# A change to a kernel

A Trainium2 kernel in raw Bass. Each change is traced through the code before it is run; then its result is given, and at the end why.

## The kernel

This version passes the check below. Parts that the changes do not touch are left out, as marked.

~~~python
from contextlib import ExitStack, contextmanager
import numpy as np
import concourse.bass as bass
from concourse import mybir
F32 = mybir.dt.float32
F32R = mybir.dt.float32r
I32 = mybir.dt.int32
U32 = mybir.dt.uint32
ALU = mybir.AluOpType
ACT = mybir.ActivationFunctionType
AX = mybir.AxisListType
P = 128
HI, LO = 0, 1
PASSES = ((HI, HI), (HI, LO), (LO, HI))
NEG = 1.0e30
class Turn:
# ... lines 17 to 22 left out
    def before(self):
# ... lines 24 to 30 left out
def semaphores(nc, phase):
    used = []
    def sem(name):
        used.append(nc.alloc_semaphore(name=f"{phase}_{name}"))
        return used[-1]
    yield sem
    nc.clear_and_free_semaphores(used)
    nc.all_engine_barrier()
class Fills:
# ... lines 40 to 54 left out
    def before(self, turn, kinds=None):
        def number(which):
# ... lines 57 to 65 left out
    def until(self, turn, fill, kinds=None):
# ... lines 67 to 69 left out
    def bank(self, turn, fill):
        base = self.before(Turn(1) if turn.reg is not None else turn)
# ... lines 72 to 76 left out
def window_attention(nc, B, T, x, Wq, bq, Wk, bk, Wv, bv, Wo, bo, x1, h2T, blanks, rest, copies):
    C = x.shape[2]
    KC = C // P
    WIN, D = 64, 32
# ... lines 81 to 98 left out
    TAIL = [[("O", 0), ("A", 0), ("M", 0)], [("O", 1), ("M", 1)], [("M", 2)]]
# ... lines 100 to 104 left out
    with ExitStack() as stack:
        def sb(name, shape, dt=F32):
            return stack.enter_context(nc.sbuf_tensor(f"w_{name}", shape, dt))
        sem = stack.enter_context(semaphores(nc, "w"))
# ... lines 109 to 115 left out
        ident = sb("ident", [P, P])
# ... lines 117 to 135 left out
        R = blanks.shape[1]
# ... lines 137 to 146 left out
        w_in = [sem(f"w_in{n}") for n in range(4)]
        w_hi, w_lo, b_in = sem("w_hi"), sem("w_lo"), sem("b_in")
        ident_done, power_ready, zeroed = sem("ident"), sem("power"), sem("zeroed")
# ... lines 150 to 179 left out
        with nc.Block() as block:
            loop = TURNS - 2
            @block.sync
            def _(sp):
# ... lines 184 to 202 left out
                def load_w(n, what):
                    if what == "kv":
                        for src, (j, e) in kv_src:
                            at = staged(n, 2 * KC)[:, j * KC:(j + 1) * KC, e * kv:(e + 1) * kv]
                            sp.dma_start(at, src).then_inc(w_in[n % ROOMS], 16)
                    else:
                        sp.dma_start(staged(n, half), what[0][0][0]).then_inc(w_in[n % ROOMS], 16)
# ... lines 210 to 217 left out
                sp.dma_start(bos[:], bo.rearrange("(a n) -> a n", a=1).to_broadcast([T, C])).then_inc(b_in, 16)
                for n, what in enumerate(plan[ROOMS:], ROOMS):
                    sp.wait_ge(w_lo, n - ROOMS + 1)
                    load_w(n, what)
                def store_x1(turn, s, at, f):
# ... lines 223 to 226 left out
                    sp.dma_start(x1[bass.ds(n, 1)].rearrange("a t c -> (a t) c"), xr[:, s, :]).then_inc(x1_out[s], 16)
# ... lines 228 to 266 left out
            def _(pool):
                make_identity(pool, ident[:], ident_done)
                pool.wait_ge(power_ready, 1)
                def factors(turn, s, mv, rs, nb, mv_ready, ve_ready, pw_ready, rs_ready):
# ... lines 271 to 273 left out
                    pool.tensor_scalar(rs[:, par, :], mv[:, par, 1:2], EPS, None, ALU.add).then_inc(ve_ready, 1)
# ... lines 275 to 285 left out
                def add_bias(turn, s):
                    pool.wait_ge(xr_in[s], turn.count(16, 16))
                    pool.nop(nofuse=True)
                    pool.tensor_tensor(xr[:, s, :], xr[:, s, :], bos[:], ALU.add).then_inc(biased, 1)
                def normalise(turn, s):
                    for u in range(2):
                        pool.wait_ge(inv_ready, turn.count(8, 2 * s + u + 1))
                        pool.nop(nofuse=True)
                        pool.tensor_tensor(probs[0:T, u], probs[0:T, u],
                                           inv[:, u, :].unsqueeze(2).to_broadcast([T, HEADS // 2, WIN]),
                                           ALU.mult).then_inc(normed, 1)
# ... lines 297 to 350 left out
            def _(act):
# ... lines 352 to 355 left out
                def fill(turn, f):
                    b = ps_f[fills.bank(turn, f)]
                    act.wait_ge(fill_ready, fills.until(turn, f))
                    if f[0] == "V":
                        src = b[0:WIN, 0:TB * KT].rearrange("p (b t) -> p b t", b=TB)[:, :, 0:WIN]
                        for e in range(2):
                            last = act.activation(vt[:, 0, :, e, :], src, ACT.Identity, bias=bvs[0:WIN, :])
                        last.then_inc(fill_hi, 1)
                        return
                    if f[0] == "M" and f[1] % 2 and not (turn.reg is None and turn.at == 0):
                        act.wait_ge(h2_out[((f[1] - 3) % TB) // 2], turn.count(16, 0) if f[1] == 3 else turn.count(16, -16))
                    if f[0] == "K":
                        for j in range(4):
                            last = act.activation(kd[D * j:D * (j + 1), HI, :, :, WIN * j:WIN * (j + 1)], both_windows(b, j),
                                                  ACT.Identity, bias=bks[D * j:D * (j + 1), :])
                        last.then_inc(fill_hi, 1)
                        return
                    for src, hi, lo, bias in places(f, b):
                        if bias is None:
                            last = act.activation(hi, src, ACT.Copy)
                        else:
                            last = act.activation(hi, src, ACT.Identity, bias=bias)
                    last.then_inc(fill_hi, 1)
# ... lines 379 to 433 left out
                def split(n, what):
                    arrivals = sum(len(kv_src) if plan[m] == "kv" else 1 for m in range(n % ROOMS, n + 1, ROOMS))
                    act.wait_ge(w_in[n % ROOMS], 16 * arrivals)
                    if what == "kv":
                        act.activation(wk[:, HI], staged(n, 2 * KC)[:, 0:KC], ACT.Copy)
                        act.activation(wv[:, HI], staged(n, 2 * KC)[:, KC:2 * KC], ACT.Copy).then_inc(w_hi, 1)
                    else:
                        act.activation(what[1][HI], staged(n, half), ACT.Copy).then_inc(w_hi, 1)
# ... lines 442 to 464 left out
            def _(dve):
# ... lines 466 to 470 left out
                def split(n, what):
                    dve.wait_ge(w_hi, n + 1)
                    if what == "kv":
                        dve.tensor_tensor(wk[:, LO], staged(n, 2 * KC)[:, 0:KC], wk[:, HI].bitcast(F32), ALU.subtract)
                        dve.tensor_tensor(wv[:, LO], staged(n, 2 * KC)[:, KC:2 * KC], wv[:, HI].bitcast(F32),
                                          ALU.subtract).then_inc(w_lo, 1)
                    else:
                        dve.tensor_tensor(what[1][LO], staged(n, half), what[1][HI].bitcast(F32), ALU.subtract) \
                            .then_inc(w_lo, 1)
# ... lines 480 to 489 left out
                def fill(turn, f):
                    b = ps_f[fills.bank(turn, f)]
                    dve.wait_ge(fill_hi, fills.until(turn, f, HALVED))
                    if f[0] == "M":
                        dve.wait_ge(fill_done, fills.until(turn, f) - 1)
                        dve.nop(nofuse=True)
                        dve.memset(mark[:], 0.0).then_inc(fill_done, 1)
                        return
                    if f[0] == "V":
                        src = b[0:WIN, 0:TB * KT].rearrange("p (b t) -> p b t", b=TB)[:, :, WIN // 2:WIN // 2 + WIN]
                        for e in range(2):
                            last = dve.tensor_scalar(vt[:, 1, :, e, :], src, bvs[0:WIN, :], None, ALU.add)
                        last.then_inc(fill_done, 1)
                        return
                    for src, hi, lo, bias in places(f, b):
                        if bias is None:
                            last = dve.tensor_tensor(lo, src, hi.bitcast(F32), ALU.subtract)
                        else:
                            last = dve.scalar_tensor_tensor(out=lo, in0=src, scalar=bias, in1=hi.bitcast(F32),
                                                            op0=ALU.add, op1=ALU.subtract)
                    last.then_inc(fill_done, 1)
# ... lines 511 to 517 left out
                def less_top(turn, s):
                    for u in range(2):
# ... lines 520 to 526 left out
                        dve.tensor_tensor(probs[0:T, u], scores,
                                          top[:, u, :].unsqueeze(2).to_broadcast([T, HEADS // 2, WIN]),
                                          ALU.subtract).then_inc(less_ready, 1)
                def totals(turn, s, u):
                    n = turn.count(8, 2 * s + u + 1)
                    dve.wait_ge(exp_ready, n)
                    dve.tensor_reduce(total[:, u, :], probs[0:T, u], AX.X, ALU.add).then_inc(total_ready, 1)
# ... lines 534 to 579 left out
                dve.wait_ge(w_lo, len(plan))
# ... lines 581 to 587 left out
            def _(pe):
# ... lines 589 to 593 left out
                def fill(turn, f):
# ... lines 595 to 608 left out
                    elif kind in "KV":
                        w = wk if kind == "K" else wv
                        if kind == "K":
                            pe.wait_ge(fill_done, fills.until(turn, ("N", TB - 1)))
# ... lines 613 to 624 left out
                    elif kind == "A":
                        at, s = back(turn, n, 1)
                        pe.wait_ge(pT_lo, at.count(8, 2 * s + 2))
                        if s == 0:
                            pe.wait_ge(fill_done, fills.until(at, ("W", 1)))
                        rows = out[:, 0:KC * T].rearrange("p (c t) -> p c t", c=KC)
# ... lines 631 to 635 left out
                    else:
# ... lines 637 to 639 left out
                        if turn.reg is None and (turn.at, n) == (0, 2):
                            pe.wait_ge(w_lo, len(plan))
# ... lines 642 to 644 left out
                def scores(turn, s):
                    if s == 0:
                        pe.wait_ge(fill_done, fills.until(turn.before(), ("Q", KC - 1)))
# ... lines 648 to 676 left out
                pe.wait_ge(w_lo, KQ_PLAN)
# ... lines 678 to 682 left out
                turn_of(Turn(TURNS - 1))
                for s, fs in enumerate(TAIL):
                    if s == 0:
# ... lines 686 to 692 stand in the diff
    CD = ctx.shape[2]
    CC = CD // P
    G = 4
    H = 2 * G
    E = wg.shape[1]
    EPS = 1e-5
    R = result.shape[1]
    MEAN, RSTD, GATE = range(C, C + 3)
    HALVES = 2
    SE = S + S % 2
    CHUNKS = [(k, min(P, SE - k)) for k in range(0, SE, P)]
# ... lines 704 to 709 left out
    NB = HALVES * B
    STEPS = NB * G
    TILES = B * T // P
# ... lines 713 to 716 left out
    def last_batch(tile):
        half, k = divmod(tile, TILES)
        return B * half + (P * (k + 1) - 1) // T
# ... lines 720 to 737 left out
        out += [("R", t, 0) for t in tiles_at(i - 1)] + [("L", t, 0) for t in tiles_at(i - 3)]
# ... lines 739 to 741 left out
    def after(i):
        return [("L", t, 0) for t in tiles_at(i - 3)] + [("R", t, 0) for t in tiles_at(i - 1)]
# ... lines 744 to 762 left out
    TAIL = range(STEPS, STEPS + 7)
# ... lines 764 to 779 left out
    PIECES = {"k": G, "v": CC, "q": KC, "o": H // 2}
# ... lines 781 to 805 left out
    with ExitStack() as stack:
        def sb(name, shape, dt=F32):
            return stack.enter_context(nc.sbuf_tensor(f"x_{name}", shape, dt))
        sem = stack.enter_context(semaphores(nc, "x"))
# ... lines 810 to 813 left out
        ident = sb("ident", [P, P])
# ... lines 815 to 818 left out
        logits = room[:, C:C + TILES * E].rearrange("p (t e) -> p t e", e=E)
# ... lines 820 to 828 left out
        mraw = sb("mraw", [T, S], mdt)
        mrow = sb("mrow", [T, 2, SE])
        top = sb("top", [T, 4])
# ... lines 832 to 838 stand in the diff
        weight_of = sb("weight_of", [P, E])
        def bank(name):
            return stack.enter_context(nc.psum_tensor(f"x_{name}", [P, 512], F32))
# ... lines 842 to 846 left out
        w_in = {(kind, n): sem(f"w_in_{kind}{n}") for kind in PIECES for n in range(PIECES[kind])}
        w_hi, w_lo = sem("w_hi"), sem("w_lo")
# ... lines 849 to 857 left out
        pT_hi, pT_lo, pv_ready, o_hi, o_lo = sem("pT_hi"), sem("pT_lo"), sem("pv"), sem("o_hi"), sem("o_lo")
# ... lines 859 to 861 left out
        stored = [sem(f"stored{n}") for n in range(2)]
# ... lines 863 to 870 left out
        def weight_source(piece):
# ... lines 872 to 878 left out
            rows = half * H * D + 2 * n * D
# ... lines 880 to 882 left out
        def source(f, b):
# ... lines 884 to 886 left out
            if kind == "V":
                rows = CHUNKS[n][1]
# ... lines 889 to 894 left out
        with nc.Block() as block:
            @block.sync
            def _(sp):
                def load_w(piece):
                    kind, half, n = piece
                    sp.dma_start(weight(piece)[LO].bitcast(F32), weight_source(piece)).then_inc(w_in[kind, n], 16)
                def load_ctx(b):
# ... lines 902 to 906 left out
                    sp.dma_start(ctxn[0:S - whole, NKC - 1, :], ctx[b, whole:S, :]).then_inc(ctx_in, 16)
                def load_mask(b):
                    if b:
                        sp.wait_ge(mrow_ready, b)
                    sp.dma_start(mraw[:], mask[b % B:b % B + 1, :].to_broadcast([T, S])).then_inc(mask_in, 16)
# ... lines 912 to 920 left out
                def load_x(quad):
                    if quad:
                        sp.wait_ge(fill_ready, until(("Q", quad - 1, H - 1)))
                    t = quad * T4 % (B * T)
# ... lines 925 to 934 stand in the diff
                    if tile < TILES:
                        sp.wait_ge(rows_added, tile + 1)
                        sp.dma_start(tile_rows(mid, tile), sums[:, tile % 2, 0:C]).then_inc(stored[tile % 2], 16)
# ... lines 938 to 944 stand in the diff
                load_ctx(0)
                load_x(0)
                for p in FIRST_SPLITS[1]:
# ... lines 948 to 958 left out
                for b in range(NB):
# ... lines 960 to 963 left out
                    if b == B - 4:
                        sp.wait_ge(fill_ready, until(("Q", B // QUAD - 1, H - 1)))
# ... lines 966 to 991 left out
                    if b == B:
                        sp.dma_start(wgs, wg.rearrange("(c p) e -> p c e", p=P)).then_inc(wg_in, 16)
                    if b in TILE_OF and TILE_OF[b] >= TILES:
                        load_base(TILE_OF[b])
                store(TILE_OF[NB - 2])
# ... lines 997 to 1004 stand in the diff
                pool.wait_ge(power_ready, 1)
                def rstd(t):
                    var = sums[:, t % 2, RSTD:RSTD + 1]
                    pool.wait_ge(mv_ready, t + 1)
                    pool.tensor_scalar(var, var, EPS, None, ALU.add).then_inc(ve_ready, 1)
                    pool.wait_ge(ve_ready, t + 1)
                    pool.tensor_tensor(var, var, power[:], ALU.pow).then_inc(rs_ready, 1)
                for i in range(STEPS):
# ... lines 1013 to 1018 left out
                    for h in range(2):
# ... lines 1020 to 1022 left out
                        pool.tensor_scalar(probs[0:T, m, 0:SE], probs[0:T, m, 0:SE], inv[:, m:m + 1], None,
                                           ALU.mult).then_inc(normed, 1)
# ... lines 1025 to 1030 left out
            def _(act):
                def split(piece):
                    kind, half, n = piece
                    hi, lo = weight(piece)
                    act.wait_ge(w_in[kind, n], 16 * (half + 1))
                    act.activation(hi, lo.bitcast(F32), ACT.Copy).then_inc(w_hi, 1)
                def split_x(quad, c):
                    act.wait_ge(x_in, 16 * (quad + 1))
                    act.activation(xT[:, HI, c], xT[:, LO, c].bitcast(F32), ACT.Copy).then_inc(x_hi, 1)
                def gate_weights(t):
                    act.wait_ge(less_ready, t + 1)
                    act.activation(weight_of[:], logits[:, t, :], ACT.Exp, bias=less[:, 1:2], scale=1.0,
                                   accum_out=sums[:, t % 2, GATE:GATE + 1]).then_inc(weights_ready, 1)
                def fill(f):
                    if f[0] == "L":
                        return
                    act.wait_ge(fill_ready, until(f))
                    if f[0] == "R":
                        act.activation(hT, ps_f[bank_of(f)][:].rearrange("p (c t) -> p c t", c=KC), ACT.Copy) \
                            .then_inc(hT_ready, 1)
                        return
                    if f[0] == "C" and f[1] >= 2 and f[2] == 0:
                        act.wait_ge(ctx_out[f[1] % 2], 16 * (f[1] // 2))
                    src, dst = source(f, ps_f[bank_of(f)])
                    act.activation(dst[HI], src, ACT.Copy).then_inc(fill_hi, 1)
                def probsT(i):
                    for h in range(2):
# ... lines 1058 to 1060 left out
                        act.activation(pT[:, HI, :, h * T:(h + 1) * T],
                                       ps_t[h][:, 0:NKC * T].rearrange("p (c t) -> p c t", c=NKC),
                                       ACT.Copy).then_inc(pT_hi, 1)
                def out(i):
                    b, g = divmod(i, G)
                    act.wait_ge(pv_ready, i + 1)
                    rows = ps_o[:, 0:T2].rearrange("p (h t) -> p h t", h=2)
                    for t0, t1, at in pieces_of(b):
                        last = act.activation(oT[:, HI, 2 * g:2 * g + 2, at:at + t1 - t0], rows[:, :, t0:t1], ACT.Copy)
                    last.then_inc(o_hi, 1)
# ... lines 1071 to 1090 left out
                for i in range(STEPS):
# ... lines 1092 to 1104 left out
                    for p in splits_at(i):
                        split(p)
                    for t in tiles_at(i - 4):
# ... lines 1108 to 1120 stand in the diff
                dve.memset(power[:], -0.5).then_inc(power_ready, 1)
                dve.memset(mrow[:, :, S:SE], -NEG)
                dve.memset(probs[0:T, :, SE:WIDE], 0.0).then_inc(padded, 1)
                def split(piece):
                    hi, lo = weight(piece)
                    dve.wait_ge(w_hi, SPLIT_NO[piece] + 1)
                    dve.tensor_tensor(lo, lo.bitcast(F32), hi.bitcast(F32), ALU.subtract).then_inc(w_lo, 1)
                def split_x(quad, c):
                    dve.wait_ge(x_hi, KC * quad + c + 1)
                    dve.tensor_tensor(xT[:, LO, c], xT[:, LO, c].bitcast(F32), xT[:, HI, c].bitcast(F32),
                                      ALU.subtract).then_inc(x_lo, 1)
# ... lines 1132 to 1137 left out
                def normal(t):
# ... lines 1139 to 1142 left out
                    dve.tensor_scalar(hn, row[:, 0:C], row[:, MEAN:MEAN + 1], row[:, RSTD:RSTD + 1],
                                      ALU.subtract, ALU.mult).then_inc(hn_ready, 1)
                def keep_logits(t):
# ... lines 1146 to 1148 left out
                    dve.tensor_copy(logits[:, t, :], ps_f[bank_of(("L", t, 0))][:, 0:E]).then_inc(logit_kept, 1)
                    dve.wait_ge(logit_kept, t + 1)
                    dve.tensor_reduce(less[:, 0:1], logits[:, t, :], AX.X, ALU.max).then_inc(top_ready, 1)
                    dve.wait_ge(top_ready, t + 1)
                    dve.tensor_scalar(less[:, 1:2], less[:, 0:1], -1.0, None, ALU.mult).then_inc(less_ready, 1)
# ... lines 1154 to 1157 left out
                def fill(f):
                    if f[0] == "R":
                        return
                    if f[0] == "L":
                        keep_logits(f[1])
                        return
                    src, dst = source(f, ps_f[bank_of(f)])
                    dve.wait_ge(fill_hi, halved(f))
                    dve.tensor_tensor(dst[LO], src, dst[HI].bitcast(F32), ALU.subtract).then_inc(fill_done, 1)
                def add(tile):
# ... lines 1168 to 1187 left out
                def probsT(i):
                    for h in range(2):
                        dve.wait_ge(pT_hi, 2 * i + h + 1)
                        dve.tensor_tensor(pT[:, LO, :, h * T:(h + 1) * T],
                                          ps_t[h][:, 0:NKC * T].rearrange("p (c t) -> p c t", c=NKC),
                                          pT[:, HI, :, h * T:(h + 1) * T].bitcast(F32), ALU.subtract).then_inc(pT_lo, 1)
                def out(i):
                    b, g = divmod(i, G)
                    dve.wait_ge(o_hi, i + 1)
                    rows = ps_o[:, 0:T2].rearrange("p (h t) -> p h t", h=2)
                    for t0, t1, at in pieces_of(b):
                        last = dve.tensor_tensor(oT[:, LO, 2 * g:2 * g + 2, at:at + t1 - t0], rows[:, :, t0:t1],
                                                 oT[:, HI, 2 * g:2 * g + 2, at:at + t1 - t0].bitcast(F32), ALU.subtract)
                    last.then_inc(o_lo, 1)
# ... lines 1202 to 1224 left out
                for i in range(STEPS):
# ... lines 1226 to 1248 left out
                    for p in splits_at(i):
                        split(p)
                    for t in tiles_at(i - 4):
# ... lines 1252 to 1257 stand in the diff
                    for t in tiles_at(i - 1):
# ... lines 1259 to 1266 stand in the diff
            @block.tensor
            def _(pe):
                pe.wait_ge(ident_done, 2)
                seen = [0]
                def weights(kind, half, piece=None):
                    n = split_all(kind, half) if piece is None else SPLIT_NO[kind, half, piece] + 1
                    if seen[0] < n:
                        pe.wait_ge(w_lo, n)
# ... lines 1275 to 1279 left out
                def fill(f):
# ... lines 1281 to 1314 left out
                    elif kind == "V":
                        weights("v", at // B)
                        k, rows = CHUNKS[n]
                        last = product(out[0:rows, 0:G * D], [(ctxT[:, at % 2, a, c, k:k + rows], wv[:, b_, c, :])
                                                              for c in range(CC) for a, b_ in PASSES])
                    else:
                        for c in range(KC):
# ... lines 1322 to 1324 left out
                            for a, b_ in PASSES:
                                last = pe.matmul(out[:, 0:T4], wq[:, a, c, n * D:(n + 1) * D], xT[:, b_, c, :],
                                                 start=c == 0 and (a, b_) == PASSES[0],
                                                 stop=c == KC - 1 and (a, b_) == PASSES[-1])
                    last.then_inc(fill_ready, 1)
# ... lines 1330 to 1336 stand in the diff
                    for h in range(h0, h1):
                        for a, b_ in PASSES:
                            last = pe.matmul(ps_r[:], oT[:, a, h, slot:slot + P], wo[:, b_, h, :],
                                             start=h == 0 and (a, b_) == PASSES[0],
                                             stop=h == H - 1 and (a, b_) == PASSES[-1])
                    if h1 == H:
                        last.then_inc(rows_ready, 1)
                def scores(i):
# ... lines 1345 to 1347 left out
                    for h in range(2):
# ... lines 1349 to 1353 left out
                        product(ps_s[h][0:T, 0:SE], [(qT[:, a, 2 * g + h, t:t + T], kT[:, b_, g, :])
                                                     for a, b_ in PASSES]).then_inc(scores_ready, 1)
# ... lines 1356 to 1365 left out
                def pv(i):
                    b, g = divmod(i, G)
                    if g == 0:
                        pe.wait_ge(fill_done, halved(("V", b, NKC - 1)))
                    pe.wait_ge(pT_lo, 2 * i + 2)
                    if i:
                        pe.wait_ge(o_lo, i)
                    product(ps_o[:, 0:T2], [(v[0:rows, a, v_slot(b, c), g * D:(g + 1) * D], pT[0:rows, b_, c, :])
                                            for c, (_, rows) in enumerate(CHUNKS) for a, b_ in PASSES]).then_inc(pv_ready, 1)
# ... lines 1375 to 1377 left out
                for i in range(STEPS):
# ... lines 1379 to 1387 left out
                    if i >= 1:
                        probsT(i - 1)
                    for f in behind_transposes(i):
# ... lines 1391 to 1403 stand in the diff
    KC = C // P
    E = W.shape[0]
# ... lines 1406 to 1413 stand in the diff
        def bank(name):
# ... lines 1415 to 1421 stand in the diff
        rT = sb("rT", [P, 2, 2, KC, P], F32R)
        y = sb("y", [P, Y, C])
        ident = sb("ident", [P, P])
# ... lines 1425 to 1431 stand in the diff
        chosen = sb("chosen", [P, TILES, E], BF16)
# ... lines 1433 to 1462 stand in the diff
        rows_in = [sem(f"rows_in{n}") for n in range(U)]
        out_done = [sem(f"out_done{n}") for n in range(Y)]
        h_ready, rT_ready, rT_hi, rT_lo = sem("h_ready"), sem("rT_ready"), sem("rT_hi"), sem("rT_lo")
        y_ps, y_biased, y_ready = sem("y_ps"), sem("y_biased"), sem("y_ready")
        def transposed(u, a):
            e, o = divmod(u, KC)
            return wT[:, a, :, e, o * P:(o + 1) * P]
        def w_bank(u):
            return ps_w[u % 4][:].rearrange("p (c t) -> p c t", c=KC)
        with nc.Block() as block:
            @block.sync
# ... lines 1474 to 1488 stand in the diff
                pool.affine_select(out=lower[:], in_=ones[:], compare_op=ALU.is_gt, fill=0.0, base=0,
                                   pattern=[[1, P]], channel_multiplier=-1).then_inc(tri_done, 1)
                make_identity(pool, ident[:], const_done)
                pool.iota(lane[:], pattern=[[1, P]], base=0, channel_multiplier=0,
# ... lines 1493 to 1499 left out
                pool.iota(spare[:], pattern=[[0, (SLOTS + Y - 1) // Y], [P, Y]], base=N + P, channel_multiplier=1,
                          allow_small_or_imprecise_dtypes=True).then_inc(iota_done, 1)
                pool.iota(steps[:].rearrange("p t e -> p (t e)"), pattern=[[1, SLOTS], [0, E]], base=0,
                          channel_multiplier=0, allow_small_or_imprecise_dtypes=True).then_inc(iota_done, 1)
                def gather(k):
# ... lines 1505 to 1510 stand in the diff
                for k in range(SLOTS):
                    pool.wait_ge(y_ready, k + 1)
                    pool.indirect_dma_start(out=out, out_offset=bass.IndirectOffsetOnAxis(ap=index[:, k:k + 1], axis=0),
                                            in_=y[:, k % Y, :], in_offset=None).then_inc(out_done[k % Y], 16)
                    if k + U < SLOTS:
                        gather(k + U)
                for n in range(Y):
                    pool.wait_ge(out_done[n], 16 * len(range(n, SLOTS, Y)))
            @block.scalar
            def _(act):
# ... lines 1521 to 1526 stand in the diff
                        act.wait_ge(y_ps, k - 1)
                    act.activation(rT[:, k % 2, HI], ps_t[k % 2][:].rearrange("p (c t) -> p c t", c=KC), ACT.Copy) \
                        .then_inc(rT_hi, 1)
            @block.vector
            def _(dve):
                count = [0]
                def link(ins):
                    count[0] += 1
                    ins.then_inc(chain, 1)
                    dve.wait_ge(chain, count[0])
                def over_e(a):
# ... lines 1538 to 1550 stand in the diff
                        .then_inc(w_lo, 1)
                link(dve.tensor_reduce(best[:], logits, AX.X, ALU.max))
                link(dve.tensor_tensor(like[:], logits, over_e(best[:]), ALU.is_equal))
                dve.wait_ge(iota_done, 1)
                link(dve.scalar_tensor_tensor(out=places[:], in0=like[:], scalar=-float(E), in1=order[:],
                                              op0=ALU.mult, op1=ALU.add))
                link(dve.tensor_reduce(best[:], places[:], AX.X, ALU.min))
                dve.tensor_tensor(chosen[:], places[:], over_e(best[:]), ALU.is_equal).then_inc(chosen_ready, 1)
# ... lines 1559 to 1572 stand in the diff
                link(dve.tensor_tensor(places[:], places[:], each, ALU.subtract))
                link(dve.scalar_tensor_tensor(out=places[:], in0=over_t(first, TILES), scalar=float(P),
                                              in1=places[:], op0=ALU.mult, op1=ALU.add))
                link(dve.tensor_tensor(places[:], places[:], like[:], ALU.mult))
                link(dve.tensor_reduce(best[:], places[:], AX.X, ALU.add))
                in_tile, of_tile = slotf[:, 0], slotf[:, 1]
# ... lines 1579 to 1589 stand in the diff
                for t in range(TILES):
                    dve.tensor_scalar(at_lane[:, t, :], lane[:], in_tile[:, t:t + 1], None, ALU.is_equal) \
                        .then_inc(lanes_ready, 1)
                dve.wait_ge(iota_done, 7)
                link(dve.tensor_tensor(ends[:], steps[:], over_t(past, SLOTS), ALU.is_ge))
# ... lines 1595 to 1598 left out
                a, b_ = ps_i[:, 0:SLOTS], ps_i[:, SLOTS:2 * SLOTS]
                dve.scalar_tensor_tensor(out=found[:, 0, :], in0=a, scalar=0.0, in1=spare[:, 0:SLOTS],
                                         op0=ALU.is_equal, op1=ALU.mult)
                dve.tensor_scalar(found[:, 1, :], a, float(P), -float(P), ALU.mult, ALU.add)
                link(dve.tensor_copy(found[:, 2, :], b_))
# ... lines 1604 to 1610 stand in the diff
                    if k >= 2:
                        dve.wait_ge(rT_ready, k - 1)
                    dve.tensor_scalar(h[:, k % 2, :], rows[:, k % U, 0:C], rows[:, k % U, MEAN:MEAN + 1],
                                      rows[:, k % U, RSTD:RSTD + 1], ALU.subtract, ALU.mult).then_inc(h_ready, 1)
                def copy_rT(k):
                    dve.wait_ge(rT_hi, k + 1)
                    dve.tensor_tensor(rT[:, k % 2, LO], ps_t[k % 2][:].rearrange("p (c t) -> p c t", c=KC),
                                      rT[:, k % 2, HI].bitcast(F32), ALU.subtract).then_inc(rT_lo, 1)
                def finish(k):
                    e = dve.value_load(owner[0:1, k:k + 1], min_val=0, max_val=E - 1)
                    dve.wait_ge(y_ps, k + 1)
                    if k >= Y:
                        dve.wait_ge(out_done[k % Y], 16 * (k // Y))
# ... lines 1624 to 1627 left out
                    dve.scalar_tensor_tensor(out=y[:, k % Y, :], in0=y[:, k % Y, :], scalar=rows[:, k % U, GATE:GATE + 1],
                                             in1=rows[:, k % U, 0:C], op0=ALU.mult, op1=ALU.add).then_inc(y_ready, 1)
# ... lines 1630 to 1634 left out
                for k in range(SLOTS):
                    if k + 2 < SLOTS:
                        normal(k + 2)
                    if k + 1 < SLOTS:
                        copy_rT(k + 1)
                    finish(k)
# ... lines 1641 to 1651 stand in the diff
                choice = chosen[:].rearrange("p t e -> p (t e)")
# ... lines 1653 to 1670 stand in the diff
                        last = pe.transpose(ps_t[k % 2][:, c * P:(c + 1) * P], h[:, k % 2, c * P:(c + 1) * P], ident[:])
                    last.then_inc(rT_ready, 1)
                def product(k):
                    e = pe.value_load(owner[0:1, k:k + 1], min_val=0, max_val=E - 1)
# ... lines 1675 to 1689 left out
def decoder_block(nc, x, ctx_1024, mask, attn_Wq, attn_bq, attn_Wk, attn_bk, attn_Wv, attn_bv, attn_Wo, attn_bo,
                  xattn_Wq, xattn_Wk, xattn_Wv, xattn_Wo, ffn_wg, ffn_W, ffn_b, out):
    B, T, C = x.shape
    S = ctx_1024.shape[1]
    E = ffn_W.shape[0]
    N = B * T
    def scratch(name, shape):
        return nc.dram_tensor(name, shape, F32, kind="Internal").ap()
    x1 = scratch("x1", [B, T, C])
    h2T = scratch("h2T", [C // P, P, N])
    x1_half = scratch("x1_half", [B, T, C])
    x2r = scratch("x2r", [out.shape[0], C + 3])
    own, copies = [], []
    for name, w in (("wq", xattn_Wq), ("wk", xattn_Wk), ("wv", xattn_Wv), ("wo", xattn_Wo)):
        own.append(scratch(f"own_{name}", list(w.shape)))
# ... lines 1705 to 1714 stand in the diff
_OUTS = [((32 * 112 + 4 * P, 512), 'float32')]
def kernel(**inputs):
    import numpy as _np
# ... lines 1718 to 1732 left out
    B, T, C = inputs['x'].shape
    return got[0][:B * T].reshape(B, T, C)
~~~

## The check

Each version is built for the chip and then run in the instruction-level simulator with its race detector on. The run must end, and the outputs must be finite and agree with the reference within bounds. A version can fail by a data race, a semaphore race, a deadlock, NaN or inf, wrong values, a read of memory that it has not written, or a refusal by the build. The simulator fills memory that was never written with NaN and refuses most reads of bytes that still belong to an earlier tile.

## Change 1, to the kernel above

~~~diff
--- before.py
+++ after.py
@@ -686,7 +686,7 @@
                         probsT(Turn(TURNS - 1), TB - 1)
                     for f in fs:
                         fill(Turn(TURNS), f)
-def cross_attention(nc, B, T, S, h2T, ctx, mask, Wq, Wk, Wv, Wo, wg, base, mid, result, room):
+def cross_attention(nc, B, T, S, h2T, ctx, mask, Wq, Wk, Wv, Wo, wg, base, mid, result, room, sums, kept):
     D = 128
     C = h2T.shape[0] * P
     KC = C // P
@@ -832,7 +832,6 @@
         bias = sb("bias", [T, 4])
         total = sb("total", [T, 4])
         inv = sb("inv", [T, 4])
-        sums = sb("sums", [P, 2, R])
         power = sb("power", [P, 1])
         st = sb("st", [P, 6])
         less = sb("less", [P, 2])
@@ -925,10 +924,12 @@
                     sp.dma_start(xT[:, LO].bitcast(F32), h2T[:, :, t:t + T4].rearrange("c p t -> p c t")) \
                         .then_inc(x_in, 16)
                 def load_base(tile):
-                    if tile >= 2:
+                    if 2 <= tile < TILES + 2:
                         sp.wait_ge(stored[tile % 2], 16 * (tile // 2))
                     if tile >= TILES:
                         sp.wait_ge(stored[tile % 2], 16 * ((tile - TILES) // 2 + 1))
+                    if tile >= TILES + 2:
+                        sp.wait_ge(kept[tile % 2], 16 * ((tile - TILES) // 2))
                     sp.dma_start(sums[:, tile % 2, 0:C], tile_rows(base if tile < TILES else mid, tile)) \
                         .then_inc(base_in[tile % 2], 16)
                 def store(tile):
@@ -938,7 +939,7 @@
                     else:
                         t = tile - TILES
                         sp.wait_ge(gate_ready, t + 1)
-                        sp.dma_start(result[t * P:(t + 1) * P, :], sums[:, tile % 2, :]).then_inc(stored[tile % 2], 16)
+                        sp.dma_start(result[t * P:(t + 1) * P, :], sums[:, tile % 2, :]).then_inc(kept[tile % 2], 16)
                 for p in FIRST_SPLITS[0]:
                     load_w(p)
                 sp.wait_ge(padded, 1)
@@ -997,8 +998,6 @@
                 load_base(TILE_OF[NB])
                 store(TILE_OF[NB - 1])
                 store(TILE_OF[NB])
-                for n in range(2):
-                    sp.wait_ge(stored[n], 16 * HALVES * TILES // 2)
             @block.gpsimd
             def _(pool):
                 make_identity(pool, ident[:], ident_done)
@@ -1108,13 +1107,12 @@
                         gate_weights(t)
                 out(STEPS - 2)
                 probsT(STEPS - 1)
+                out(STEPS - 1)
                 for i in TAIL:
                     for f in after(i):
                         fill(f)
                     for t in tiles_at(i - 4):
                         gate_weights(t)
-                    if i == STEPS:
-                        out(STEPS - 1)
             @block.vector
             def _(dve):
                 dve.memset(ctxn[96:P, NKC - 1, :], 0.0).then_inc(padded, 1)
@@ -1252,6 +1250,7 @@
                         gate(t)
                 out(STEPS - 2)
                 probsT(STEPS - 1)
+                out(STEPS - 1)
                 for i in TAIL:
                     for f in after(i):
                         fill(f)
@@ -1259,8 +1258,6 @@
                         normal(t)
                     for t in tiles_at(i - 4):
                         gate(t)
-                    if i == STEPS:
-                        out(STEPS - 1)
                     for t in tiles_at(i):
                         add(TILES + t)
                         stats(t)
@@ -1330,7 +1327,7 @@
                 def rows(tile, h0, h1):
                     if h0 == 0:
                         weights("o", tile // TILES)
-                        pe.wait_ge(o_lo, G * (last_batch(tile) + 1))
+                        pe.wait_ge(o_lo, G * (last_batch(tile) + 1) if tile < HALVES * TILES - 1 else STEPS - 2)
                         if tile:
                             pe.wait_ge(rows_added, tile)
                     slot = tile * P % RING
@@ -1391,13 +1388,18 @@
                         fill(f)
                 pv(STEPS - 2)
                 probsT(STEPS - 1)
-                for i in TAIL:
+                rows(HALVES * TILES - 1, 0, 4)
+                pv(STEPS - 1)
+                for f in after(STEPS):
+                    fill(f)
+                pe.wait_ge(o_lo, STEPS - 1)
+                rows(HALVES * TILES - 1, 4, 6)
+                pe.wait_ge(o_lo, STEPS)
+                rows(HALVES * TILES - 1, 6, H)
+                for i in TAIL[1:]:
                     for f in after(i):
                         fill(f)
-                    if i == STEPS:
-                        pv(STEPS - 1)
-                        rows(HALVES * TILES - 1, 0, H)
-def expert_ffn(nc, B, T, C, x2r, logits, W, b, out):
+def expert_ffn(nc, B, T, C, x2r, kept, logits, W, b, out):
     N = B * T
     R = x2r.shape[1]
     MEAN, RSTD, GATE = range(C, C + 3)
@@ -1406,8 +1408,10 @@
     TILES = N // P
     SLOTS = TILES + E - 1
     BF16 = mybir.dt.bfloat16
-    U = 8
+    U = 7
     Y = 4
+    WN = 6
+    POOLED = 10
     with ExitStack() as stack:
         def sb(name, shape, dt=F32):
             return stack.enter_context(nc.sbuf_tensor(f"m_{name}", shape, dt))
@@ -1415,7 +1419,7 @@
             return stack.enter_context(nc.psum_tensor(f"m_{name}", [P, 512], F32))
         sem = stack.enter_context(semaphores(nc, "m"))
         wT = sb("wT", [P, 2, KC, E, C], F32R)
-        wn = sb("wn", [P, 4, C])
+        wn = sb("wn", [P, WN, C])
         bias = sb("bias", [P, E, C])
         rows = sb("rows", [P, U, R])
         h = sb("h", [P, 2, C])
@@ -1425,7 +1429,9 @@
         owner = sb("owner", [P, SLOTS], I32)
         index = sb("index", [P, SLOTS], U32)
         order = sb("order", [P, TILES, E])
-        before = sb("before", [P, TILES, E])
+        before = sb("before", [P, E, TILES])
+        summed = sb("summed", [P, E, TILES])
+        resets = sb("resets", [P, E, TILES])
         like = sb("like", [P, TILES, E])
         places = sb("places", [P, TILES, E])
         best = sb("best", [P, TILES])
@@ -1433,30 +1439,34 @@
         slotf = sb("slotf", [P, 2, TILES])
         number = sb("number", [P, 2, 1, E])
         start = sb("start", [P, E])
+        ones_e = sb("ones_e", [P, E])
         ownerf = sb("ownerf", [P, SLOTS])
         steps = sb("steps", [P, SLOTS, E])
         ends = sb("ends", [P, SLOTS, E])
         lower = sb("lower", [P, P], BF16)
         ones = sb("ones", [P, P], BF16)
-        lane = sb("lane", [P, P])
-        kinds = sb("kinds", [P, SLOTS])
-        tile1 = sb("tile1", [P, TILES])
+        lane = sb("lane", [P, P], BF16)
+        kinds = sb("kinds", [P, SLOTS], BF16)
+        tile1 = sb("tile1", [P, TILES], BF16)
+        of_tile_b = sb("of_tile_b", [P, TILES], BF16)
         own = sb("own", [P, 1])
         spare = sb("spare", [P, (SLOTS + Y - 1) // Y * Y])
-        found = sb("found", [P, 4, SLOTS])
         at_lane = y[:].rearrange("p a c -> p (a c)").bitcast(BF16)[:, 0:TILES * P].rearrange("p (t s) -> p t s", t=TILES)
+        found = y[:].rearrange("p a c -> p (a c)")[:, TILES * P // 2:TILES * P // 2 + 3 * SLOTS] \
+            .rearrange("p (a k) -> p a k", a=3)
         at_tile = h[:].rearrange("p a c -> p (a c)").bitcast(BF16)[:, 0:TILES * 2 * SLOTS] \
             .rearrange("p (t a k) -> p t a k", t=TILES, a=2)
-        assert TILES * P <= 2 * Y * C and TILES * 2 * SLOTS <= 4 * C
+        assert TILES * P // 2 + 3 * SLOTS <= Y * C and TILES * 2 * SLOTS <= 4 * C
         ps_t = [bank(f"t{n}") for n in range(2)]
         ps_y = [bank(f"y{n}") for n in range(2)]
         ps_r = [bank(f"r{n}") for n in range(2)]
         ps_i = bank("i")
         ps_w = ps_t + ps_y
         UNITS = E * KC
+        resets_done = sem("resets_done")
         const_done, tri_done, iota_done = sem("const"), sem("tri"), sem("iota")
-        w_in = [sem(f"w_in{n}") for n in range(4)]
-        w_ready, w_hi, w_lo = sem("w_ready"), sem("w_hi"), sem("w_lo")
+        w_in = [sem(f"w_in{n}") for n in range(WN)]
+        w_ready, w_hi, w_raw, w_pooled, w_lo = sem("w_ready"), sem("w_hi"), sem("w_raw"), sem("w_pooled"), sem("w_lo")
         chain, chosen_ready, ranked = sem("chain"), sem("chosen"), sem("ranked")
         lanes_ready, inverted, index_ready, owner_ready = sem("lanes"), sem("inverted"), sem("index"), sem("owner")
         bias_in = sem("bias_in")
@@ -1474,15 +1484,18 @@
             def _(sp):
                 for u in range(UNITS):
                     e, o = divmod(u, KC)
-                    if u >= 4:
-                        sp.wait_ge(w_ready, u - 3)
-                    sp.dma_start(wn[:, u % 4, :], W[e, o * P:(o + 1) * P, :]).then_inc(w_in[u % 4], 16)
+                    if u >= WN:
+                        sp.wait_ge(w_ready, u - WN + 1)
+                    sp.dma_start(wn[:, u % WN, :], W[e, o * P:(o + 1) * P, :]).then_inc(w_in[u % WN], 16)
                 sp.dma_start(bias[:].rearrange("p e o -> p (e o)"),
                              b.rearrange("e o -> (e o)").rearrange("(a n) -> a n", a=1)
                              .to_broadcast([P, E * C])).then_inc(bias_in, 16)
             @block.gpsimd
             def _(pool):
                 pool.memset(ones[:], 1.0).then_inc(tri_done, 1)
+                pool.memset(resets[:, :, 1:TILES], 1.0)
+                pool.memset(resets[:, :, 0:1], 0.0).then_inc(resets_done, 1)
+                pool.memset(ones_e[:], 1.0).then_inc(resets_done, 1)
                 pool.iota(order[:].rearrange("p t e -> p (t e)"), pattern=[[0, TILES], [1, E]], base=0,
                           channel_multiplier=0, allow_small_or_imprecise_dtypes=True).then_inc(iota_done, 1)
                 pool.wait_ge(tri_done, 1)
@@ -1505,6 +1518,12 @@
                     pool.indirect_dma_start(out=rows[:, k % U, :], out_offset=None, in_=x2r,
                                             in_offset=bass.IndirectOffsetOnAxis(ap=index[:, k:k + 1], axis=0)) \
                         .then_inc(rows_in[k % U], 16)
+                for u in range(POOLED):
+                    pool.wait_ge(w_raw, u + 1)
+                    pool.tensor_tensor(transposed(u, LO), transposed(u, LO).bitcast(F32), transposed(u, HI).bitcast(F32),
+                                       ALU.subtract).then_inc(w_pooled, 1)
+                for n in range(2):
+                    pool.wait_ge(kept[n], 16 * len(range(n, TILES, 2)))
                 pool.wait_ge(index_ready, 1)
                 for k in range(U):
                     gather(k)
@@ -1521,6 +1540,8 @@
                 for u in range(UNITS):
                     act.wait_ge(w_ready, u + 1)
                     act.activation(transposed(u, HI), w_bank(u), ACT.Copy).then_inc(w_hi, 1)
+                    if u < POOLED:
+                        act.activation(transposed(u, LO).bitcast(F32), w_bank(u), ACT.Copy).then_inc(w_raw, 1)
                 for k in range(SLOTS):
                     act.wait_ge(rT_ready, k + 1)
                     if k >= 2:
@@ -1538,13 +1559,6 @@
                     return a.unsqueeze(2).to_broadcast([P, a.shape[1], E])
                 def over_t(a, n):
                     return a.unsqueeze(1).to_broadcast([P, n, E])
-                def running_sum(a, b_, n):
-                    d = 1
-                    while d < n:
-                        dve.tensor_copy(b_[:, 0:d], a[:, 0:d])
-                        link(dve.tensor_tensor(b_[:, d:n], a[:, d:n], a[:, 0:n - d], ALU.add))
-                        a, b_, d = b_, a, 2 * d
-                    return a
                 def low_w(u):
                     dve.wait_ge(w_hi, u + 1)
                     dve.tensor_tensor(transposed(u, LO), w_bank(u), transposed(u, HI).bitcast(F32), ALU.subtract) \
@@ -1559,14 +1573,17 @@
                 link(dve.tensor_tensor(like[:], places[:], over_e(best[:]), ALU.is_equal))
                 dve.wait_ge(ranked, 1)
                 inside, each = (ps_r[k][:, 0:TILES * E].rearrange("p (t e) -> p t e", e=E) for k in range(2))
-                link(dve.tensor_copy(before[:], each))
-                upto = running_sum(before[:], order[:], TILES)
+                link(dve.tensor_copy(before[:], each.rearrange("p t e -> p e t")))
+                dve.wait_ge(resets_done, 2)
+                link(dve.tensor_tensor_scan(summed[:].rearrange("p e t -> p (e t)"), resets[:].rearrange("p e t -> p (e t)"),
+                                            before[:].rearrange("p e t -> p (e t)"), 0.0, ALU.mult, ALU.add))
+                upto = summed[:].rearrange("p e t -> p t e")
                 tiles = number[:, 0].rearrange("p a e -> p (a e)")
                 link(dve.tensor_scalar(tiles, upto[:, TILES - 1, :], 1.0 / P, 0.5 - 0.5 / P, ALU.mult, ALU.add))
                 link(dve.tensor_scalar(tiles, tiles, 8388608.0, None, ALU.add))
                 link(dve.tensor_scalar(tiles, tiles, -8388608.0, None, ALU.add))
-                link(dve.tensor_copy(start[:], tiles))
-                past = running_sum(start[:], number[:, 1].rearrange("p a e -> p (a e)"), E)
+                link(dve.tensor_tensor_scan(start[:], ones_e[:], tiles, 0.0, ALU.mult, ALU.add))
+                past = start[:]
                 first = ownerf[:, 0:E]
                 dve.tensor_tensor(first, past, tiles, ALU.subtract)
                 link(dve.tensor_tensor(places[:], inside, upto, ALU.add))
@@ -1579,11 +1596,12 @@
                 link(dve.tensor_scalar(of_tile, best[:], 1.0 / P, 0.5 / P - 0.5, ALU.mult, ALU.add))
                 link(dve.tensor_scalar(of_tile, of_tile, 12582912.0, None, ALU.add))
                 link(dve.tensor_scalar(of_tile, of_tile, -12582912.0, None, ALU.add))
+                dve.tensor_copy(of_tile_b[:], of_tile)
                 link(dve.scalar_tensor_tensor(out=in_tile, in0=of_tile, scalar=-float(P), in1=best[:],
                                               op0=ALU.mult, op1=ALU.add))
                 dve.wait_ge(iota_done, 6)
                 link(dve.tensor_tensor(at_tile[:, :, 1, :], kinds[:].unsqueeze(1).to_broadcast([P, TILES, SLOTS]),
-                                       of_tile.unsqueeze(2).to_broadcast([P, TILES, SLOTS]), ALU.is_equal))
+                                       of_tile_b[:].unsqueeze(2).to_broadcast([P, TILES, SLOTS]), ALU.is_equal))
                 dve.tensor_tensor(at_tile[:, :, 0, :], at_tile[:, :, 1, :],
                                   tile1[:].unsqueeze(2).to_broadcast([P, TILES, SLOTS]), ALU.mult)
                 link(dve.tensor_scalar(at_tile[:, :, 1, :], at_tile[:, :, 1, :], own[:, 0:1], None, ALU.mult))
@@ -1604,7 +1622,7 @@
                 link(dve.tensor_tensor(found[:, 0, :], found[:, 0, :], found[:, 1, :], ALU.add))
                 link(dve.tensor_tensor(found[:, 0, :], found[:, 0, :], found[:, 2, :], ALU.add))
                 dve.tensor_copy(index[:], found[:, 0, :]).then_inc(index_ready, 1)
-                for u in range(UNITS):
+                for u in range(POOLED, UNITS):
                     low_w(u)
                 def normal(k):
                     dve.wait_ge(rows_in[k % U], 16 * (k // U + 1))
@@ -1641,11 +1659,13 @@
             @block.tensor
             def _(pe):
                 def transpose_w(u):
-                    pe.wait_ge(w_in[u % 4], 16 * (u // 4 + 1))
-                    if u >= 4:
-                        pe.wait_ge(w_lo, u - 3)
+                    pe.wait_ge(w_in[u % WN], 16 * (u // WN + 1))
+                    if 4 <= u < POOLED + 4:
+                        pe.wait_ge(w_raw, u - 3)
+                    elif u >= 4:
+                        pe.wait_ge(w_lo, u - POOLED - 3)
                     for c in range(KC):
-                        last = pe.transpose(ps_w[u % 4][:, c * P:(c + 1) * P], wn[:, u % 4, c * P:(c + 1) * P], ident[:])
+                        last = pe.transpose(ps_w[u % 4][:, c * P:(c + 1) * P], wn[:, u % WN, c * P:(c + 1) * P], ident[:])
                     last.then_inc(w_ready, 1)
                 pe.wait_ge(tri_done, 2)
                 pe.wait_ge(chosen_ready, 1)
@@ -1653,18 +1673,20 @@
                 pe.matmul(ps_r[0][:, 0:TILES * E], lower[:], choice, start=True, stop=True)
                 pe.matmul(ps_r[1][:, 0:TILES * E], ones[:], choice, start=True, stop=True).then_inc(ranked, 1)
                 pe.wait_ge(const_done, 2)
-                for u in range(4):
+                for u in range(POOLED + 4):
                     transpose_w(u)
                 for t in range(TILES):
                     pe.wait_ge(lanes_ready, t + 1)
                     last = pe.matmul(ps_i[:, 0:2 * SLOTS], at_lane[:, t, :], at_tile[:, t].rearrange("p a k -> p (a k)"),
                                      start=t == 0, stop=t == TILES - 1)
                 last.then_inc(inverted, 1)
-                for u in range(4, UNITS):
+                for u in range(POOLED + 4, UNITS):
                     transpose_w(u)
                 def transpose(k):
                     pe.wait_ge(h_ready, k + 1)
-                    pe.wait_ge(w_lo, UNITS)
+                    if k == 0:
+                        pe.wait_ge(w_lo, UNITS - POOLED)
+                        pe.wait_ge(w_pooled, POOLED)
                     if k >= 2:
                         pe.wait_ge(rT_lo, k - 1)
                     for c in range(KC):
@@ -1705,10 +1727,12 @@
         copies.append((own[-1], w))
     window_attention(nc, B, T, x, attn_Wq, attn_bq, attn_Wk, attn_bk, attn_Wv, attn_bv, attn_Wo, attn_bo, x1, h2T,
                      x2r[N:], out[N:], copies)
-    with nc.sbuf_tensor("room", [P, C + N // P * E + C // P * E], F32) as room:
-        cross_attention(nc, B, T, S, h2T, ctx_1024, mask, *own, ffn_wg, x1, x1_half, x2r, room)
+    with nc.sbuf_tensor("room", [P, C + N // P * E + C // P * E], F32) as room, \
+            nc.sbuf_tensor("sums", [P, 2, C + 3], F32) as sums, semaphores(nc, "b") as sem:
+        kept = [sem(f"kept{n}") for n in range(2)]
+        cross_attention(nc, B, T, S, h2T, ctx_1024, mask, *own, ffn_wg, x1, x1_half, x2r, room, sums, kept)
         logits = room[:, C:C + N // P * E].rearrange("p (t e) -> p t e", e=E)
-        expert_ffn(nc, B, T, C, x2r, logits, ffn_W, ffn_b, out)
+        expert_ffn(nc, B, T, C, x2r, kept, logits, ffn_W, ffn_b, out)
 _INS = ['x', 'ctx_1024', 'mask_BxS2_bf1', 'L0_attn_Wq', 'L0_attn_bq', 'L0_attn_Wk', 'L0_attn_bk', 'L0_attn_Wv',
         'L0_attn_bv', 'L0_attn_Wo', 'L0_attn_bo', 'L0_xattn_Wq', 'L0_xattn_Wk', 'L0_xattn_Wv', 'L0_xattn_Wo',
         'L0_ffn_wg', 'L0_ffn_W', 'L0_ffn_b']
~~~

### Trace

1. Hunks in order.
- `cross_attention` takes `sums` and `kept`; the local `sums` goes.
- `load_base` limits the `stored` wait to tiles below TILES+2 and adds a `kept` wait; second-half stores raise `kept`; the closing `stored` waits go.
- ACT and DVE run `out(STEPS - 1)` before the tail.
- PE `rows` gets a smaller `o_lo` wait for the last tile, and that tile is split 0-4, 4-6, 6-H around `pv(STEPS - 1)` and `after(STEPS)`.
- `expert_ffn`: U 8 to 7, `wn` 4 to 6 rooms, `before` relaid as [P,E,TILES], new `summed`, `resets`, `ones_e`, `of_tile_b`; `lane`, `kinds`, `tile1` in BF16; `found` placed in `y`; new semaphores.
- Pool subtracts for ten weight units, ACT writes a raw copy, scans replace `running_sum`, and PE does 14 transposes before the inversion.
- The caller allocates `sums` and two `kept` semaphores.

2. Shapes. `_OUTS` gives 32*112 rows by 512, so B=32, T=112, C=512, KC=4, N=3584, TILES=28, NB=64, STEPS=256. E is not printed; E=8 is taken for the sums, giving UNITS=32 and SLOTS=35.

3. Do `stored` and `kept` count right? The first half raises each `stored` 14 times, to 224. Tile 2 waits `stored[0]` 16, tile 27 waits `stored[1]` 208, tiles 28 and 29 wait 224. Tile 30 waits `stored[0]` 32 (long met) and `kept[0]` 16, which is the store of tile 28 from slot 0. Tile 55 waits `kept[1]` 16*13, the store of tile 53, which the order before the change also required. Each slot is drained before it is refilled.

4. What did the removed waits protect? They covered the clearing of `stored`, the landing of `result` and the last stores' reads of `sums`. Every `stored` increment was already met by SP at tiles 28 and 29, so no late increment hits the clear. The last stores raise `kept`, which belongs to phase "b" and outlives both calls. They read `sums`, which is also outside and which nobody writes again. The readers of `x2r` are the gathers, and Pool first runs `pool.wait_ge(kept[n], 16 * len(range(n, TILES, 2)))`, 224 for each n. The DMA page asks for the full count, and this is it.

5. Does the last tile read complete `oT`? Heads 0-3 of batch 63 come from steps 252 and 253, so `o_lo` 254 = STEPS-2 suffices. Heads 4-5 come from step 254, covered by 255. Heads 6-7 come from step 255, covered by 256. Batch 62 is older. `start` is at h==0 and `stop` at h==7. `product` and the fills between them use `ps_o` and `ps_f`, not `ps_r`, so no start flag cuts the open group. ACT and DVE can write heads 4-5 during the reads of 0-3, and heads 6-7 during the reads of 4-5, which are different bytes.

6. Can the tail lock? PE issues rows(55,0,4), waiting `rows_added` 55 (tile 54, added in the main loop; its exact step is left out), then `pv(255)`, waiting `pT_lo` 512 and `o_lo` 255. DVE reaches both through `out(254)` and `probsT(255)`. ACT `out(255)` waits `pv_ready` 256, then DVE `out(255)` waits `o_hi` 256. PE then fills `after(256)`; its R needs `normal` on DVE, which follows `out(255)` and the L logits of the same trip. The L fill is issued first by PE. PE finishes the rows and DVE `add(55)` follows. There is no cycle.

7. PE and ACT over the weight banks. Units 0-3 are free. Unit 4 waits `w_raw` 1, set after ACT has read bank 0 twice. Unit 13 waits `w_raw` 10 (unit 9, bank 1). Unit 14 waits `w_lo` 1, now unit 10 in bank 2; unit 31 waits 18, which is unit 27. All match bank u%4. DVE and ACT never share a bank: DVE reads unit u after `w_hi` u+1, while ACT moves to the next bank and has no raw copy for u>=10.
   SP: unit 6 waits `w_ready` 1 for room 0, unit 31 waits 26 for room 1 (unit 25). PE waits 16*(u//6+1), at u=31 96, the sixth load of room 1 (1, 7, ..., 31).

8. Pool's subtract: is `LO` written first? ACT writes `transposed(u, LO)` in F32 and raises `w_raw`; `HI` was written just before on the same FIFO engine. Pool reads both from SBUF, never PSUM, and writes F32R in place element by element on its own partitions. PE waits `w_lo` 22 and `w_pooled` 10 before transpose(0), ahead of any product. The left-out lines of `product` may hold more waits, but these already suffice.

9. Can the new order lock? Pool's loop needs PE's first ten transposes, which need `tri_done` 2, `chosen_ready` and `const_done` 2, all raised by Pool's earlier code or by DVE. PE reaches the inversion without `w_lo`, so DVE's index comes before low_w(10). Pool waits `index_ready` only afterwards. It closes.

10. The scans. `resets` is 0 at t=0 of each e and 1 elsewhere; state = resets*state + before gives inclusive sums per expert, in the (e t) order that `before` was copied in. `upto` views it back as (t e). `inside + upto - each` is unchanged in meaning. `start` is the scan of `tiles` with ones, inclusive like the old result. `resets_done` 2 is raised by the last of three Pool memsets; each core works in order, so the unmarked memset is done. Scan sources are SBUF and fp32, all starting at partition 0, so the hazard of differing quadrants is absent.

11. BF16 operands: lane is at most 127, kinds and tile1 at most about 35, so exact. `of_tile_b` is copied after the linked `of_tile`; the next linked instruction completes after it on the FIFO engine and DVE waits for its chain value before reading. The iota lines for `kinds` and `tile1` are partly left out; their flag cannot be read.

12. Does `found` collide? `at_lane` takes 3584 bf16 = 1792 floats; `found` takes 1792 to 1897 of 2048. Only rows 0, 1, 2 are used. `y` is first overwritten in finish(0), after rows gathered with the index, so all reads of `found` are done.

13. U=7: gather(k+7) follows `y_ready` k+1, and finish(k) was the last reader of slot k%7. normal waits 16*(k//7+1); k=34 waits 80, the fifth load of slot 6.

14. Space in phase m, bytes per partition: wT 131072, wn 12288, bias 16384, rows 14420, h 4096, rT 8192, y 8192, ident 512 = 195156. owner and index 280; six [28,8] fp32 tensors 5376; best 112, chosen 448, slotf 224, number 64, start and ones_e 64, ownerf 140, steps and ends 2240 = 204104. lower and ones 512, lane 256, kinds 70, tile1 and of_tile_b 112, own 4, spare 144 = 205202. room 3072 and sums 4120 give 212394. The limit is about 208 KiB, so about 400 bytes remain; rounding every tensor to 32 bytes costs about 180 more. It fits, narrowly. Phase x does not grow, and phase w holds neither tensor.

15. Weighing: no race, cycle or wrong count follows from the printed lines. The riskiest new access is the gather of `x2r` after the phase-end wait was dropped, closed by Pool's `kept` wait of 224. The remaining doubts are the margin of about 400 bytes and unseen builder rules for F32R output on Pool. The version is expected to pass.

Verdict before the run: it passes the check (chance of passing: 83 in 100).

### Result

The version passed the check.

## Why change 1 passed

A near version failed with a data race:

~~~text
RaceCondition: Single-core race (core 0)
WRITE(m_ones) without proper synchronization with prior op READ(x_sums) that updates b_kept0 to 224, but this WRITE only waited on b_kept0 >= 208 since its last clear or decrement (32 increments before that are not counted). The prior op is SDMA packets on HWDGE queue of SP (qSPDynamicHW) engines 0,1,2,3,4,5,6,7,8,9,10,11,12,13,14,15 (#484 on engine 0).
[cut]
~~~

From that version to this one:

~~~diff
--- before.py
+++ after.py
@@ -687,5 +687,5 @@
                     for f in fs:
                         fill(Turn(TURNS), f)
-def cross_attention(nc, B, T, S, h2T, ctx, mask, Wq, Wk, Wv, Wo, wg, base, mid, result, room, kept):
+def cross_attention(nc, B, T, S, h2T, ctx, mask, Wq, Wk, Wv, Wo, wg, base, mid, result, room, sums, kept):
     D = 128
     C = h2T.shape[0] * P
@@ -833,5 +833,4 @@
         total = sb("total", [T, 4])
         inv = sb("inv", [T, 4])
-        sums = sb("sums", [P, 2, R])
         power = sb("power", [P, 1])
         st = sb("st", [P, 6])
@@ -1410,5 +1409,5 @@
     SLOTS = TILES + E - 1
     BF16 = mybir.dt.bfloat16
-    U = 8
+    U = 7
     Y = 4
     WN = 6
@@ -1453,9 +1452,10 @@
         own = sb("own", [P, 1])
         spare = sb("spare", [P, (SLOTS + Y - 1) // Y * Y])
-        found = sb("found", [P, 4, SLOTS])
         at_lane = y[:].rearrange("p a c -> p (a c)").bitcast(BF16)[:, 0:TILES * P].rearrange("p (t s) -> p t s", t=TILES)
+        found = y[:].rearrange("p a c -> p (a c)")[:, TILES * P // 2:TILES * P // 2 + 3 * SLOTS] \
+            .rearrange("p (a k) -> p a k", a=3)
         at_tile = h[:].rearrange("p a c -> p (a c)").bitcast(BF16)[:, 0:TILES * 2 * SLOTS] \
             .rearrange("p (t a k) -> p t a k", t=TILES, a=2)
-        assert TILES * P <= 2 * Y * C and TILES * 2 * SLOTS <= 4 * C
+        assert TILES * P // 2 + 3 * SLOTS <= Y * C and TILES * 2 * SLOTS <= 4 * C
         ps_t = [bank(f"t{n}") for n in range(2)]
         ps_y = [bank(f"y{n}") for n in range(2)]
@@ -1728,7 +1728,8 @@
     window_attention(nc, B, T, x, attn_Wq, attn_bq, attn_Wk, attn_bk, attn_Wv, attn_bv, attn_Wo, attn_bo, x1, h2T,
                      x2r[N:], out[N:], copies)
-    with nc.sbuf_tensor("room", [P, C + N // P * E + C // P * E], F32) as room, semaphores(nc, "b") as sem:
+    with nc.sbuf_tensor("room", [P, C + N // P * E + C // P * E], F32) as room, \
+            nc.sbuf_tensor("sums", [P, 2, C + 3], F32) as sums, semaphores(nc, "b") as sem:
         kept = [sem(f"kept{n}") for n in range(2)]
-        cross_attention(nc, B, T, S, h2T, ctx_1024, mask, *own, ffn_wg, x1, x1_half, x2r, room, kept)
+        cross_attention(nc, B, T, S, h2T, ctx_1024, mask, *own, ffn_wg, x1, x1_half, x2r, room, sums, kept)
         logits = room[:, C:C + N // P * E].rearrange("p (t e) -> p t e", e=E)
         expert_ffn(nc, B, T, C, x2r, kept, logits, ffn_W, ffn_b, out)
~~~

The easiest place to break is the pair of last stores, now that `sp.wait_ge(stored[n], 16 * HALVES * TILES // 2)` is gone. They read `sums` and raise `kept`, and SP's last wait on `kept[0]` is in `load_base(54)`: 16*((54-28)//2) = 208. The store of tile 54 takes it to 224, and nothing at the phase end waits for that.

The near version still had `sums = sb("sums", [P, 2, R])` inside `cross_attention`, so its bytes were freed for the next phase. Its message names this: the write of `m_ones` against the read of `x_sums`, with `b_kept0` waited only to 208 of 224. `pool.memset(ones[:], 1.0)` is Pool's first instruction there, long before Pool's wait on `kept`.

Here `nc.sbuf_tensor("sums", [P, 2, C + 3], F32) as sums` stands in the caller's `with`, around both calls. No `m_` tensor can take those bytes, and no printed `expert_ffn` line writes them. `U = 7` frees 2060 bytes and `found` inside `y` frees 560 (with E=8), which wins back 2620 of the 4120 bytes this keeps.

The stored rows are the other half: Pool waits for 224 on each `kept` before its first gather of `x2r`. The rule that the full count means landed data is stated by the Trainium skill's DMA page.

On a chip. No chip run of this version is shown, and a pass in the simulator leaves that open.

The trace in hindsight. Step 4 decided it: the last stores read `sums`, "also outside and which nobody writes again", which is exactly what the near version lacked. Step 15 ranked the `x2r` gather as riskiest; the near run shows the reuse of the `sums` bytes was at least as fragile. Step 14 recounts to 212394 bytes, about 400 under the limit of about 208 KiB; it rests on the guess E=8 and a guessed rounding. The pass settles the fit, and the doubt about Pool's F32R output for build and simulator only. Step 6 on when tile 54 is added, step 8 on `product` and step 11 on the flags of `kinds` and `tile1` rest on left-out lines.

To carry over. When a phase-end wait on outgoing DMAs is removed, check separately who next reads the stored data and who next takes the SBUF bytes the DMAs still read. For each, a wait for the full completion count serves or, for the source, an allocation that outlives the next phase and that nobody writes there.
